# A change to a kernel

A Trainium2 kernel in raw Bass. Each change is traced through the code before it is run; then its result is given, and at the end why.

## The inputs

From the reference program:

~~~python
kernel_name = 'mk_gnn_preln_d1_gnn_r8_7d2c9c'
~~~

The reference program's inputs, by name, type and shape:

~~~text
x: float32 [6250, 128]
src: int32 [100000]
dst: int32 [100000]
edge_type_8: int32 [100000]
node_type_8: int32 [6250]
L0_gnn_Wk: float32 [2, 8, 128, 128]
L0_gnn_Wq: float32 [2, 8, 128, 128]
L0_gnn_Wv: float32 [2, 8, 128, 128]
L0_gnn_Wa: float32 [2, 8, 128, 128]
L0_gnn_pri: float32 [2, 8, 8]
L0_gnn_Watt: float32 [2, 8, 8, 16, 16]
L0_gnn_Wmsg: float32 [2, 8, 8, 16, 16]
L0_gnn_skip: float32 [2, 8]
L0_gnn_ln_g: float32 [2, 128]
L0_gnn_ln_b: float32 [2, 128]
L0_gnn_Wff: float32 [128, 128]
L0_gnn_bff: float32 [128]
~~~

## The kernel

This version passes the check below. Parts that the changes do not touch are left out, as marked.

~~~python
import concourse.bass as bass
from concourse import mybir
from contextlib import ExitStack
F32 = mybir.dt.float32
BF16 = mybir.dt.bfloat16
I32 = mybir.dt.int32
ALU = mybir.AluOpType
ACT = mybir.ActivationFunctionType
AX = mybir.AxisListType
P = 128
N = 6250
E = 100000
D = 128
H = 8
HS = D // H
TN = 8
# ... lines 17 to 22 left out
G = 14
GH = G * H
B = 56
U = 4
T = B * G
# ... lines 28 to 44 left out
def constants(nc, sb, sem, weights):
# ... lines 46 to 52 left out
    c["before"] = sb("before", [P, P])
    c["ones"] = sb("ones", [P, P])
    c["tile_mask"] = sb("tile_mask", [GH, G])
    c["head_of_row"] = sb("head_of_row", [GH, H])
# ... lines 57 to 59 left out
    c["number_i"], c["number"] = sb("number_i", [P, 1], I32), sb("number", [P, 1])
    made, copied = sem("constants_made"), sem("constants_copied")
    with nc.Block() as block:
        @block.sync
        def _(sp):
            sp.wait_ge(cleared, 2 * L)
            with nc.allow_non_contiguous_dma(reason="small weights, once"):
                for l in range(L):
# ... lines 68 to 72 left out
                    for hd in range(H):
                        sp.dma_start(c["pri"][l][hd * HS:(hd + 1) * HS, :],
                                     weights["pri"][l, hd:hd + 1, :].to_broadcast([HS, R])).then_inc(c["relations_in"], 16)
        @block.gpsimd
        def _(pool):
# ... lines 78 to 89 left out
            g.affine_select(out=c["tile_mask"][:, :], in_=one[0:GH, 0:G], compare_op=ALU.is_ge, fill=0.0,
# ... lines 91 to 97 left out
        def _(dve):
# ... lines 99 to 102 left out
            nc.vector.tensor_copy(c["number"][:, :], c["number_i"][:, :]).then_inc(copied, 1)
            nc.vector.tensor_copy(c["row"][:, :], c["type_iota_i"][:, :]).then_inc(copied, 1)
            nc.vector.tensor_copy(c["type_iota"][:, :], c["type_iota_i"][:, 0:TN]).then_inc(copied, 1)
            nc.vector.tensor_reduce(c["head_of_row"][:, :],
                                    c["ident"][0:GH, 0:GH].rearrange("p (g h) -> p h g", h=H),
                                    axis=AX.X, op=ALU.add).then_inc(copied, 1)
    return c
def edge_lists(nc, sem, dst, src, etype, edge_dst, edge_key, unsorted):
# ... lines 111 to 114 left out
    with ExitStack() as st:
        sb = lambda n, s, d=F32: st.enter_context(nc.sbuf_tensor(n, s, d))
# ... lines 117 to 120 left out
        with nc.Block() as block:
# ... lines 122 to 135 left out
            def _(dve):
# ... lines 137 to 143 left out
                v.scalar_tensor_tensor(out=srcs[:, :], in0=srcs[:, :], scalar=float(R), in1=rels[:, :],
                                       op0=ALU.mult, op1=ALU.add).then_inc(keyed, 1)
# ... lines 146 to 156 left out
def edge_sort(nc, c, sem, edge_dst, edge_key, unsorted, slots):
    s = Signals(sem, "sort")
    C1, C2 = 10, 6
    with ExitStack() as st:
        sb = lambda n, sh, d=F32: st.enter_context(nc.sbuf_tensor(f"s_{n}", sh, d))
        dst, key = sb("dst", [P, T], I32), sb("key", [P, T], I32)
        dstf, number = sb("dstf", [P, T]), sb("number", [P, T])
        after, diag, same = sb("after", [P, P]), sb("diag", [P, P]), sb("same", [P, P])
        zero, count, run = sb("zero", [P, NT]), sb("count", [P, NT]), sb("run", [P, NT])
        col, rank, total, held, place = (sb(n, [P, 1]) for n in ("col", "rank", "total", "held", "place"))
# ... lines 167 to 175 left out
        with nc.Block() as block:
# ... lines 177 to 189 left out
            def _(dve):
                v = nc.vector
                def chain(at):
# ... lines 193 to 199 left out
                with where_unsorted(dve):
                    then = chain(0)
# ... lines 202 to 206 left out
                    with dve.Fori(0, T) as t:
                        dve.wait_ge(s["go"], t * 3 + 1)
                        then = chain(t * C1 + 4)
                        then(v.tensor_copy(col[:, :], dstf[:, bass.ds(t, 1)]))
                        then(v.tensor_copy(idx[:, :], dst[:, bass.ds(t, 1)]))
                        then(v.tensor_scalar(diag[:, :], c["ident"][:, :], col[:, 0:1], None, ALU.mult))
                        dve.wait_ge(s["pe"], t + 1)
                        then(v.tensor_scalar(same[:, :], ps[:, :], col[:, 0:1], None, ALU.is_equal))
                        then(v.reduce_sum(total[:, :], same[:, :], axis=AX.X))
                        then(v.tensor_tensor(same[:, :], same[:, :], after[:, :], ALU.mult))
# ... lines 217 to 219 left out
                        then(v.tensor_copy(number[:, bass.ds(t, 1)], rank[:, :]))
                        then(v.tensor_tensor(total[:, :], total[:, :], held[:, :], ALU.add), wait=False)
                    then = chain(4 + T * C1)
# ... lines 223 to 227 left out
                    with dve.Fori(0, T) as t:
                        dve.wait_ge(s["go"], (t + T) * 3 + 2)
                        then = chain(t * C2 + (4 + T * C1 + 3))
                        then(v.tensor_copy(idx[:, :], dst[:, bass.ds(t, 1)]))
                        then(v.tensor_copy(key_c[:, :], key[:, bass.ds(t, 1)]))
                        then(v.tensor_copy(rank[:, :], number[:, bass.ds(t, 1)]))
# ... lines 234 to 245 left out
                    nc.tensor.matmul(ps1[:, :], c["before"][:, :], run[:, NT - 1:NT], start=True, stop=True).then_inc(s["pe"], 1)
            @block.gpsimd
            def _(pool):
# ... lines 249 to 252 left out
                with where_unsorted(pool):
                    pool.wait_ge(s["slots"], 16)
                    ready()
                    with pool.Fori(0, T) as t:
# ... lines 257 to 261 left out
                        g.indirect_dma_start(out=slots[:, :], out_offset=at(idx), in_=total[:, :], in_offset=None).then_inc(s["put"], 16)
# ... lines 263 to 280 left out
def edge_tables(nc, c, sem, x, ntype, edge_dst, edge_key, tab, scratch):
    s = Signals(sem, "tables")
    with ExitStack() as st:
        sb = lambda n, sh, d=F32: st.enter_context(nc.sbuf_tensor(n, sh, d))
# ... lines 285 to 299 left out
        lrb = sb("e_lrb", [GH, B, P])
# ... lines 301 to 304 left out
        ends_, size, tiles_, upto, shift_ = (sb(f"e_{n}", [P, TN]) for n in ("ends", "size", "tiles", "upto", "shift"))
# ... lines 306 to 311 left out
        ps_before, ps_all = (st.enter_context(nc.psum_tensor(f"e_ps_{n}", [P, 512], F32)) for n in ("before", "all"))
# ... lines 313 to 317 left out
        with nc.Block() as block:
            @block.sync
            def _(sp):
# ... lines 321 to 324 left out
                sp.dma_start(scratch["rows"].rearrange("(p t) d -> p t d", t=TT), blank[:, :, :].to_broadcast([P, TT, XW])).then_inc(s["blanked"], 16)
                sp.dma_start(scratch["q"].rearrange("(p t) d -> p t d", t=NT), zero_q[:, :, :].to_broadcast([P, NT, D])).then_inc(s["blanked"], 16)
# ... lines 327 to 347 left out
                for to, of in ((tab["new"], scratch["new"]), (tab["pass"], scratch["pas"])):
                    sp.dma_start(to[:, :], of.rearrange("(p w) -> p w", p=1).to_broadcast([H, T])).then_inc(s["rows_in"], 16)
                rank_d = scratch["rank"].rearrange("(b g o e) -> g o b e", g=G, e=P, o=1)
                for g in range(G):
                    sp.dma_start(lrb[g * H:(g + 1) * H, :, :], rank_d[g].to_broadcast([H, B, P])).then_inc(s["lrb_in"], 16)
# ... lines 353 to 355 left out
            def _(dve):
# ... lines 357 to 378 left out
                then(v.tensor_tensor(r3, c3, c3[:, :, 0:1].to_broadcast([Q, K7, P]), ALU.subtract))
                then(v.tensor_scalar(new_f[:, :], s3[:, :, 0], -BIG, None, ALU.mult))
                v.tensor_copy(rank_b[:, :], rank[:, :]).then_inc(s["rank16"], 1)
                did(v.scalar_tensor_tensor(out=pas_f[:, :], in0=r3[:, :, P - 1], scalar=-BIG, in1=new_f[:, :],
                                           op0=ALU.mult, op1=ALU.add))
# ... lines 384 to 390 left out
                def by_kind():
# ... lines 392 to 396 left out
                    def per_kind(a):
                        return a[:, :].rearrange("p (k o) -> p k o", o=1).to_broadcast([P, TN, NT])
                    flat = lambda a: a[:, :, :].rearrange("p k t -> p (k t)")
                    then(v.tensor_tensor(one_of[:, :, :], nt_i[:, :].rearrange("p (o t) -> p o t", o=1).to_broadcast([P, TN, NT]),
# ... lines 401 to 411 left out
                    then(v.tensor_tensor_scan(upto[:, :], tiles_[:, :], tiles_[:, :], 0.0, ALU.add, ALU.max))
                    then(v.tensor_tensor(shift_[:, :], upto[:, :], tiles_[:, :], ALU.subtract))
                    then(v.scalar_tensor_tensor(out=shift_[:, :], in0=shift_[:, :], scalar=float(P), in1=ends_[:, :], op0=ALU.mult, op1=ALU.subtract))
# ... lines 415 to 418 left out
                    then(v.tensor_tensor(order["at"][:, :, :], order["at"][:, :, :], one_of[:, :, :], ALU.mult))
                    then(v.reduce_sum(place[:, :], order["at"][:, :, :].rearrange("p k t -> p t k"), axis=AX.X))
                    then(v.tensor_scalar(astray[:, :], nt_i[:, :], float(TN), AWAY, ALU.is_equal, ALU.mult))
# ... lines 422 to 425 left out
                    then(v.tensor_tensor(reached[:, :, :], tile_n[:, :].rearrange("p (t o) -> p t o", o=1).to_broadcast([P, TT, TN]),
                                         upto[:, :].rearrange("p (o k) -> p o k", o=1).to_broadcast([P, TT, TN]), ALU.is_ge))
# ... lines 428 to 430 left out
                    then(v.tensor_tensor(tab["type"][:, :, :], kind[:, :].rearrange("p (t o) -> p t o", o=1).to_broadcast([P, TT, TN]),
                                         c["type_iota"][:, :].rearrange("p (o k) -> p o k", o=1).to_broadcast([P, TT, TN]), ALU.is_equal))
                def hots(b, u, i):
                    if i is not None:
                        dve.wait_ge(s["counted"], b - 1)
                    v.tensor_tensor(hot_lo[u][:, :, :], row_b[:, :].rearrange("p (o e) -> p o e", o=1).to_broadcast([P, G, P]),
                                    lo_t[:, bass.ds(b * G, G)].rearrange("p (g o) -> p g o", o=1).to_broadcast([P, G, P]),
# ... lines 438 to 456 left out
                then(v.tensor_tensor(pre[:, :], pre[:, :], has[:, :], ALU.mult))
# ... lines 458 to 464 left out
                did(v.tensor_scalar(tab["seam"][:, :, 1:P], tab["seam"][:, :, 1:P], -BIG, None, ALU.mult))
                dve.wait_ge(s["rows_in"], 48)
                then(v.tensor_scalar(tab["through"][:, :], tab["pass"][:, :], 0.0, None, ALU.is_equal))
                did(v.tensor_scalar(tab["apart"][:, :], tab["through"][:, :], -1.0, 1.0, ALU.mult, ALU.add))
# ... lines 469 to 513 left out
            def _(pool):
# ... lines 515 to 525 left out
                def offsets(b, u, i):
                    if i is not None:
                        pool.wait_ge(s["hot_hi"], b - 1)
                    g.tensor_tensor(off_hi[u][:, :, :], row_b[:, 0:NT].rearrange("p (o e) -> p o e", o=1).to_broadcast([P, G, NT]),
                                    hi_t[:, bass.ds(b * G, G)].rearrange("p (g o) -> p g o", o=1).to_broadcast([P, G, NT]),
# ... lines 531 to 544 left out
def node_stage(nc, c, s, own, spent, l, tab, scratch, acc, weights, out):
# ... lines 546 to 555 left out
        before = l if signals is not ag_in else l - 1
# ... lines 557 to 560 left out
    with ExitStack() as st:
        sb = lambda n, sh, d=F32: st.enter_context(nc.sbuf_tensor(f"n{l}_{n}", sh, d))
# ... lines 563 to 603 left out
        with nc.Block(no_gpsimd_drain=True) as block:
# ... lines 605 to 628 left out
            def _(dve):
                v = nc.vector
                regs = {n: [dve.alloc_register(f"dve_{n}{l}_{k}") for k in range(4)] for n in ("kind", "kind_a")}
                if not first:
# ... lines 633 to 641 left out
                    v.tensor_tensor(by_type[:, :, :], tab["type"][:, :, :],
                                    skip[:, :].rearrange("p (o t) -> p o t", o=1).to_broadcast([P, TT, TN]), ALU.mult).then_inc(s["by_type"], 1)
# ... lines 644 to 648 left out
                if not last:
                    dve.wait_ge(c["relations_in"], 16 * 3 * H * L)
                    v.tensor_scalar(pri[:, :], pri[:, :], float(HS) ** -0.5, None, ALU.mult).then_inc(s["pri"], 1)
                    dve.wait_ge(s["pri"], 1)
                    v.tensor_tensor(bd[0][:, :, :], bd[0][:, :, :],
                                    pri[:, :].rearrange("p (r o) -> p r o", o=1).to_broadcast([P, R, 2 * HS]),
                                    ALU.mult).then_inc(s["built"], 1)
# ... lines 656 to 673 left out
                def residual(i):
                    dve.wait_ge(rows_in[i // TL], 16)
                    v.tensor_tensor(h[:, i, :], h[:, i, :], gain_in[:, :], ALU.mult).then_inc(s["h_gain"], 1)
# ... lines 677 to 686 left out
                def mix(i):
                    u = i % 2
                    dve.wait_ge(s["differ"], i + 1)
                    v.scalar_tensor_tensor(out=h[:, i, :], in0=act_out[u][:, :], scalar=al[:, i:i + 1], in1=h[:, i, :],
                                           op0=ALU.mult, op1=ALU.add).then_inc(s["mix"], 1)
# ... lines 692 to 710 left out
                def inverses(k):
                    four = slice(4 * k, 4 * k + 4)
                    dve.wait_ge(s["root"], k + 1)
                    v.reciprocal(rstd[:, four], var[:, four]).then_inc(s["rstd"], 1)
                    if first:
                        dve.wait_ge(s["rstd"], k + 1)
                        v.scalar_tensor_tensor(out=off[:, four], in0=mean_var[:, four, 0], scalar=-1.0, in1=rstd[:, four],
                                               op0=ALU.mult, op1=ALU.mult).then_inc(s["off"], 1)
                def normalise(i):
# ... lines 720 to 724 left out
                    v.tensor_scalar(norm[i % NQ][:, :], h[:, i, :], mean_var[:, i, 0:1], rstd[:, i:i + 1],
                                    ALU.subtract, ALU.mult).then_inc(s["norm"], 1)
# ... lines 727 to 776 left out
            def _(act):
# ... lines 778 to 780 left out
                if not first:
                    load(skip[:, :], weights["skip"][l - 1:l, :].to_broadcast([P, TN]), s["w_small"])
# ... lines 783 to 786 left out
                if last:
                    load(gain_in[:, :], weights["ln_g"][l - 2:l - 1, :].to_broadcast([P, D]), s["w_small"])
                    load(shift_in[:, :], weights["ln_b"][l - 2:l - 1, :].to_broadcast([P, D]), s["w_small"])
                    load(bff[:, :], weights["bff"].rearrange("(o d) -> o d", o=1).to_broadcast([P, D]), s["w_small"])
# ... lines 791 to 927 left out
                        pe.wait_ge(s["y"], i)
                    t.matmul(ps_out[:, 0:D], ht[i % 2][:, :], wff[:, :], start=True, stop=True).then_inc(s["y_ps"], 1)
                def step(i):
                    if real(i) and not last:
                        relate(i)
                    if real(i + 1):
                        turn_rows(i + 1)
                    if real(i + 7) and not first:
                        linear(i + 7)
                    if real(i + 1):
                        if last:
                            finish(i + 1)
                        else:
                            project(i + 1)
                    if real(i + 8) and not first:
                        turn_sums(i + 8)
                over(step)
            @block.gpsimd
            def _(pool):
                g = nc.gpsimd
                at = lambda ap, i: bass.IndirectOffsetOnAxis(ap=ap[:, i:i + 1], axis=0)
                def gather(i):
                    if i == 0:
                        pool.wait_ge(s["blank"], AG)
                        for u in range(4):
                            pool.wait_ge(a_out[u], 16 * len(range(u, GROUPS, 4)))
                    if i >= AG:
                        pool.wait_ge(s["ag_ps"], i - AG + 1)
                    g.indirect_dma_start(out=ag[i % AG][:, :], out_offset=None, in_=scratch["agg"][:, :], in_offset=at(tab["slot"], i),
                                         bounds_check=NP - 1, oob_is_err=False).then_inc(ag_in[i % AG], 16)
                def put_q(i):
                    if first and i % TL == 0:
                        pool.wait_ge(s["index"], 2 * (i // TL + 1))
                    pool.wait_ge(s["q_sb"], i + 1)
                    g.indirect_dma_start(out=scratch["q"][:, :], out_offset=at(tab["slot"], i), in_=q_sb[i % NQ][:, :], in_offset=None,
                                         bounds_check=NP - 1, oob_is_err=False).then_inc(q_put[i % NQ], 16)
                def put_kv(i):
                    pool.wait_ge(s["kv_a"], 2 * i + 2)
                    pool.wait_ge(s["kv_v"], 2 * i + 2)
                    g.indirect_dma_start(out=scratch["kv"].rearrange("(n r) d -> n (r d)", r=R), out_offset=at(tab["id"], i),
                                         in_=kv[i % KV][:, :, :, :].rearrange("p r a d -> p (r a d)"), in_offset=None,
                                         bounds_check=N - 1, oob_is_err=False).then_inc(kv_put[i % KV], 16)
                def put_out(i):
                    pool.wait_ge(s["y"], i + 1)
                    g.indirect_dma_start(out=out[:, :], out_offset=at(tab["id"], i), in_=y[i % NQ][:, :], in_offset=None,
                                         bounds_check=N - 1, oob_is_err=False).then_inc(q_put[i % NQ], 16)
                if not first:
                    for i in range(AG - 1):
                        gather(i)
                def step(i):
                    if real(i + 7 + AG) and not first:
                        gather(i + 7 + AG)
                    if real(i + 1) and not last:
                        put_q(i + 1)
                    if real(i):
                        if last:
                            put_out(i)
                        else:
                            put_kv(i)
                over(step)
                for u in range(NQ):
                    pool.wait_ge(q_put[u], count(q_put, u, len(range(u, TT, NQ))))
                if not last:
                    for u in range(KV):
                        pool.wait_ge(kv_put[u], count(kv_put, u, len(range(u, TT, KV))))
def edge_stage(nc, c, s, rows_in, spent, l, tab, scratch, acc):
    q_in = [s[f"q_in{u}"] for u in range(2)]
    ranks_in = [s[f"ranks_in{u}"] for u in range(2)]
    EARLY = 8
    FOUR = 4
    NF = -(-G // FOUR)
    AHEAD = 2 * U
    fours = [range(FOUR * k, min(G, FOUR * (k + 1))) for k in range(NF)]
    with ExitStack() as st:
        sb = lambda n, sh, d=F32: st.enter_context(nc.sbuf_tensor(f"g{l}_{n}", sh, d))
        pb = lambda n, sh: st.enter_context(nc.psum_tensor(f"g{l}_{n}", sh, F32))
        ids = [sb(f"ids{u}", [P, U * G], I32) for u in range(2)]
        rows = [sb(f"rows{j}", [P, G, 2 * D]) for j in range(U)]
        qw = [sb(f"qw{u}", [P, G, D]) for u in range(2)]
        rank_row = [sb(f"rank_row{u}", [P, G * P], BF16) for u in range(2)]
# ... lines 1008 to 1014 stand in the diff
        below, grown, part, share = (sb(n, [H, 2, G]) for n in ("below", "grown", "part", "share"))
        whole = sb("whole", [H, G])
        seam = sb("seam", [GH, P + 1], BF16)
        same = sb("same", [GH, P + 1], BF16)
        scale = [sb(f"scale{u}", [P, 2, G]) for u in range(2)]
        gained = [sb(f"gained{u}", [P, 1]) for u in range(2)]
        ps_q = [pb(f"ps_q{u}", [P, FOUR, D]) for u in range(2)]
        ps_hot = [pb(f"ps_hot{u}", [P, FOUR, P]) for u in range(2)]
# ... lines 1023 to 1028 stand in the diff
            for j in range(U):
                body(0, j, j)
            with engine.Fori(1, count // U) as i:
                for j in range(U):
                    body(i, j, i * U + j)
            if after:
                after()
        def in_flight(i, j, b):
            whole_ = isinstance(b, int)
            return tuple(None if whole_ and not 0 <= b - n < B else (b - n, (j - n) % U) for n in range(3))
        def early(b, n):
            return isinstance(b, int) and b < n
        def windows(engine, regs, b, g):
            if g % 4 == 0:
                engine.reg_load(regs, tab["w0"][0:1, bass.ds(b * NB + g, 4)])
            return engine.snap(regs[g % 4], min_val=0, max_val=N)
        with nc.Block(no_gpsimd_drain=True) as block:
            @block.sync
            def _(sp):
                spent.clear(sp)
                regs = [sp.alloc_register(f"sp_window{l}_{k}") for k in range(4)]
                rank_d = scratch["rank16"].rearrange("(b o w) -> b o w", o=1, w=G * P)
                def ranks(b, u):
                    sp.dma_start(rank_row[u][:, :], rank_d[bass.ds(b, 1), :, :].rearrange("b o w -> (b o) w").to_broadcast([P, G * P])).then_inc(ranks_in[u], 16)
                def batch(i, j, b):
                    u = j % 2
                    if not early(b, 2):
                        sp.wait_ge(s["spread"], (b - 1) * NF)
                    for g in range(G):
                        w = windows(sp, regs, b, g)
                        sp.dma_start(qw[u][:, g, :], scratch["q"][bass.ds(w, P), :]).then_inc(q_in[u], 16)
                    if not early(b, 1):
                        sp.wait_ge(s["hot_t"], b)
                    ranks(b + 1, 1 - u)
                ranks(0, 0)
                over(sp, batch, None)
                sp.wait_ge(ranks_in[0], (B // 2 + 1) * 16)
            @block.gpsimd
            def _(pool):
                g_ = nc.gpsimd
                def number(first, u):
                    g_.tensor_copy(ids[u][:, :], tab["key"][:, bass.ds(first * G, U * G)]).then_inc(s["ids"], 1)
                def batch(b, j, half, turn):
                    for g in range(G):
                        if g % FOUR == 0 and not early(b, U):
                            pool.wait_ge(s["sums"], (b - U) * NF + g // FOUR + 1)
                            pool.sem_inc(s["go"], 1)
                        if g == EARLY and j == U - 1:
                            number(b + 1, 1 - half)
                        if g == 0 and j == 0:
                            pool.wait_ge(s["ids"], turn + 1)
                            pool.sem_inc(s["go"], 1)
                        g_.indirect_dma_start(out=rows[j][:, g, :], out_offset=None, in_=scratch["kv"][:, :],
                                              in_offset=bass.IndirectOffsetOnAxis(ap=ids[half][:, j * G + g:j * G + g + 1], axis=0)).then_inc(rows_in[2 * j + (g >= EARLY)], 16)
                def eight(first, turn):
                    for n in range(AHEAD):
                        batch(first + n, n % U, n // U, turn + n // U)
                number(0, 0)
                eight(0, 0)
                with pool.Fori(1, B // AHEAD) as i:
                    eight(i * AHEAD, i * 2)
                pool.wait_ge(s["ids"], B // U + 1)
            @block.vector
            def _(dve):
                v = nc.vector
                def one_hot(b, u, turn):
                    dve.wait_ge(ranks_in[u], turn * 16)
# ... lines 1096 to 1102 stand in the diff
                    if k == 0:
                        dve.wait_ge(rows_in[2 * j], (i + 1) * 16 * EARLY)
                    if k * FOUR == EARLY:
                        dve.wait_ge(rows_in[2 * j + 1], (i + 1) * 16 * (G - EARLY))
                    half = rows[j][:, four[0]:four[-1] + 1, 0:D]
                    dve.wait_ge(s["spread"], b * NF + k + 1)
                    v.tensor_tensor(half, half, ps_q[k % 2][:, 0:len(four), :], ALU.mult).then_inc(s["prod"], 1)
                def scores(j, b):
                    dve.wait_ge(s["prod"], b * NF + NF)
                    v.reduce_sum(score[:, :, :], rows[j][:, :, 0:D].rearrange("p g (h d) -> p g h d", h=H),
                                 axis=AX.X).then_inc(s["score"], 1)
                def of_tiles(a):
                    return c["tile_mask"][:, :].rearrange("p (o g) -> p o g", o=1).to_broadcast([GH, 2, G]), \
                        a[:, 0:P:P - 1].rearrange("p (a o) -> p a o", o=1).to_broadcast([GH, 2, G])
                def own_maxima(b):
                    dve.wait_ge(s["score_t"], b + 1)
                    dve.wait_ge(s["flags"], 2 * b + 2)
                    v.tensor_tensor_scan(fwd[:, :], seam[:, 0:P], score_t, -BIG, ALU.add, ALU.max).then_inc(s["chain"], 1)
                    dve.wait_ge(s["chain"], b * CHAIN + 1)
                    v.tensor_tensor_scan(top[:, ::-1], seam[:, 1:P + 1][:, ::-1], fwd[:, ::-1], -BIG, ALU.add, ALU.max).then_inc(s["chain"], 1)
                    dve.wait_ge(s["chain"], b * CHAIN + 2)
                    v.tensor_tensor(shifted[:, :], score_t, top[:, :], ALU.subtract).then_inc(s["shifted"], 1)
                    mask, two = of_tiles(top)
                    v.tensor_tensor(ends[:, 0:2, :], mask, two, ALU.mult).then_inc(s["ends"], 1)
                def own_shares(b):
                    dve.wait_ge(s["exp_t"], b + 1)
                    v.tensor_tensor_scan(upto[:, :], same[:, 0:P], exp_t[:, :], 0.0, ALU.mult, ALU.add).then_inc(s["chain"], 1)
                    dve.wait_ge(s["chain"], b * CHAIN + 3)
                    v.tensor_tensor_scan(total[:, ::-1], seam[:, 1:P + 1][:, ::-1], upto[:, ::-1], -BIG, ALU.add, ALU.max).then_inc(s["chain"], 1)
# ... lines 1132 to 1140 stand in the diff
                                         tops[:, bass.ds(b * G, 1)], ALU.add, ALU.max).then_inc(s["chain"], 1)
                    dve.wait_ge(s["chain"], b * CHAIN + 6)
                    v.tensor_tensor(before[:, :], tops[:, bass.ds(b * G, G)], tab["new"][:, bass.ds(b * G, G)], ALU.add).then_inc(s["chain"], 1)
                    dve.wait_ge(s["chain"], b * CHAIN + 7)
                    v.tensor_tensor(joint[:, :], before[:, :], first_top, ALU.max).then_inc(s["chain"], 1)
                    dve.wait_ge(s["chain"], b * CHAIN + 8)
                    v.tensor_tensor(below[:, 1, :], first_top, joint[:, :], ALU.subtract).then_inc(s["below"], 1)
                    v.tensor_tensor(below[:, 0, :], before[:, :], joint[:, :], ALU.subtract).then_inc(s["below"], 1)
                def joined_sums(b):
                    dve.wait_ge(s["grown"], b + 1)
                    v.tensor_tensor(coeff[:, :], grown[:, 0, :], tab["through"][:, bass.ds(b * G, G)], ALU.mult).then_inc(s["chain"], 1)
                    v.tensor_tensor(add[:, :], grown[:, 1, :], tab["apart"][:, bass.ds(b * G, G)], ALU.max).then_inc(s["chain"], 1)
                    v.tensor_tensor(part[:, 1, :], grown[:, 1, :], first_sum, ALU.mult).then_inc(s["chain"], 1)
                    dve.wait_ge(s["chain"], b * CHAIN + 10)
                    v.tensor_tensor(add[:, :], add[:, :], last_sum, ALU.mult).then_inc(s["chain"], 1)
                    dve.wait_ge(s["chain"], b * CHAIN + 12)
                    v.tensor_tensor_scan(sums_of[:, bass.ds(b * G + 1, G)], coeff[:, :], add[:, :], sums_of[:, bass.ds(b * G, 1)],
                                         ALU.mult, ALU.add).then_inc(s["chain"], 1)
                    dve.wait_ge(s["chain"], b * CHAIN + 13)
                    v.tensor_tensor(part[:, 0, :], grown[:, 0, :], sums_of[:, bass.ds(b * G, G)], ALU.mult).then_inc(s["chain"], 1)
                    dve.wait_ge(s["chain"], b * CHAIN + 14)
                    v.tensor_tensor(whole[:, :], part[:, 0, :], part[:, 1, :], ALU.add).then_inc(s["chain"], 1)
                    dve.wait_ge(s["chain"], b * CHAIN + 15)
                    v.reciprocal(whole[:, :], whole[:, :]).then_inc(s["chain"], 1)
                    dve.wait_ge(s["chain"], b * CHAIN + 16)
                    v.tensor_tensor(share[:, :, :], part[:, :, :], whole[:, :].rearrange("p (o g) -> p o g", o=1).to_broadcast([H, 2, G]),
                                    ALU.mult).then_inc(s["share"], 1)
                def messages(b, j):
                    dve.wait_ge(s["alpha_ps"], b + 1)
                    half = rows[j][:, :, D:2 * D].rearrange("p g (h d) -> p g h d", h=H)
                    v.tensor_tensor(half, half, alpha_ps.rearrange("p (g h o) -> p g h o", h=H, o=1).to_broadcast([P, G, H, HS]),
                                    ALU.mult).then_inc(s["message"], 1)
                def step(i, j, b):
                    new, mid, old = in_flight(i, j, b)
                    if new:
                        products(i, j, b, 0)
                    if mid:
                        own_maxima(mid[0])
                    if new:
                        products(i, j, b, 1)
                    if new and in_flight(i, j + 1, b + 1)[0]:
                        one_hot(b + 1, (j + 1) % 2, i * 2 + (j + 1) // 2 + 1)
                    if mid:
                        own_shares(mid[0])
                    if new:
                        products(i, j, b, 2)
                    if mid:
                        joined_tops(mid[0])
                    if new:
                        products(i, j, b, 3)
                    if mid:
                        messages(*mid)
                        joined_sums(mid[0])
                    if new:
                        scores(j, b)
# ... lines 1196 to 1203 stand in the diff
                over(dve, step, end, B - U)
            @block.scalar
            def _(act):
                a = nc.scalar
                regs = [act.alloc_register(f"act_window{l}_{k}") for k in range(4)]
                def means(b, j, k, tiles):
                    for g in tiles:
                        w = windows(act, regs, b, g)
# ... lines 1212 to 1218 stand in the diff
                                     scale=scale[j % 2][:, 1, g:g + 1]).then_inc(s["gained"], 1)
                        if not (early(b, 1) and g == 0):
                            act.wait_ge(s["copied"], b * G + g)
                        a.activation(acc[:, bass.ds(w + 1, P - 1)], ps_sum[k % 2][:, g % FOUR, 1:P], ACT.Copy).then_inc(s["copied"], 1)
                        act.wait_ge(s["gained"], b * G + g + 1)
                        if not (early(b, 1) and g == 0):
                            act.wait_ge(s["joined"], b * G + g)
                        at = acc[:, bass.ds(w, 1)]
                        a.activation(at, at, ACT.Identity, scale=scale[j % 2][:, 0, g:g + 1], bias=gained[g % 2][:, :]).then_inc(s["joined"], 1)
                def turned(b, j, k):
                    four = fours[k]
                    act.wait_ge(s["turned_ps"], b * NF + k + 1)
                    a.activation(hot[j][:, four[0]:four[-1] + 1, :], ps_hot[k % 2][:, 0:len(four), :], ACT.Copy).then_inc(s["turned"], 1)
                def flags(b):
                    if not early(b, 1):
                        act.wait_ge(s["alpha"], b)
                    of_batch = tab["seam"][:, bass.ds(b, 1), :].rearrange("p o e -> p (o e)")
                    a.activation(seam[:, :], of_batch, ACT.Copy).then_inc(s["flags"], 1)
                    a.activation(same[:, :], of_batch, ACT.Relu, bias=c["ones"][0:GH, 0:1]).then_inc(s["flags"], 1)
                def step(i, j, b):
                    new, mid, old = in_flight(i, j, b)
                    if mid:
                        act.wait_ge(s["shifted"], mid[0] + 1)
                        a.activation(exp_t[:, :], shifted[:, :], ACT.Exp).then_inc(s["exp_t"], 1)
                    if old:
                        means(*old, 0, fours[0])
                    if new:
                        turned(b, j, 0)
                    if old:
                        means(*old, 1, fours[1])
                    if mid:
                        act.wait_ge(s["below"], 2 * mid[0] + 2)
                        a.activation(grown[:, :, :], below[:, :, :], ACT.Exp).then_inc(s["grown"], 1)
                    if new:
                        turned(b, j, 1)
                    if old:
                        means(*old, 2, fours[2])
                    if new:
                        turned(b, j, 2)
                    if mid:
                        act.wait_ge(s["scale_ps"], mid[0] + 1)
                        a.activation(scale[mid[1] % 2][:, :, :], scale_ps.rearrange("p (a g) -> p a g", a=2), ACT.Copy).then_inc(s["scale_sb"], 1)
                    if old:
                        means(*old, 3, fours[3])
                    if new:
                        turned(b, j, 3)
                        flags(b)
                def end():
                    for n in range(2):
                        step(B // U, n, B + n)
                over(act, step, end)
                act.wait_ge(s["joined"], T)
            @block.tensor
            def _(pe):
                t = nc.tensor
                def sums(b, j, k):
                    if k == 0:
                        pe.wait_ge(s["message"], b + 1)
                        pe.wait_ge(s["turned"], (b + 1) * NF)
                    if not (early(b, 1) and k < 2):
                        pe.wait_ge(s["joined"], b * G + fours[k - 2][-1] + 1 if k >= 2 else (b - 1) * G + fours[k + 2][-1] + 1)
                    for g in fours[k]:
                        ins = t.matmul(ps_sum[k % 2][:, g % FOUR, :], rows[j][:, g, D:2 * D], hot[j][:, g, :], start=True, stop=True)
                    ins.then_inc(s["sums"], 1)
                def turn(b, j, k):
                    if not (early(b, 1) and k < 2):
                        pe.wait_ge(s["turned"], b * NF + k - 1)
                    for n, g in enumerate(fours[k]):
                        ins = t.transpose(ps_hot[k % 2][:, n, :], hot_t[j % 2][:, g, :], c["ident"][:, :])
                    ins.then_inc(s["turned_ps"], 1)
                def spread(i, j, b, k):
                    if k == 0:
                        pe.wait_ge(q_in[j % 2], (i * 2 + j // 2 + 1) * 16 * G)
                        pe.wait_ge(s["hot_t"], b + 1)
                    if not (early(b, 1) and k < 2):
                        pe.wait_ge(s["prod"], b * NF + k - 1)
                    for n, g in enumerate(fours[k]):
                        ins = t.matmul(ps_q[k % 2][:, n, :], hot_t[j % 2][:, g, :], qw[j % 2][:, g, :], start=True, stop=True)
                    ins.then_inc(s["spread"], 1)
                def step(i, j, b):
                    new, mid, old = in_flight(i, j, b)
                    if new:
                        spread(i, j, b, 0)
                        spread(i, j, b, 1)
                    if mid:
                        pe.wait_ge(s["score"], mid[0] + 1)
                        t.transpose(score_t, score[:, :, :].rearrange("p g h -> p (g h)"), c["ident"][:, :]).then_inc(s["score_t"], 1)
                    if old:
                        sums(*old, 0)
                    if new:
                        turn(b, j, 0)
                        spread(i, j, b, 2)
                    if old:
                        sums(*old, 1)
                    if new:
                        turn(b, j, 1)
                    if mid:
                        pe.wait_ge(s["ends"], 2 * mid[0] + 2)
                        t.matmul(ends_ps, c["head_of_row"][:, :], ends[:, :, :].rearrange("p a g -> p (a g)"), start=True, stop=True).then_inc(s["ends_ps"], 1)
                        pe.wait_ge(s["alpha"], mid[0] + 1)
                        t.transpose(alpha_ps, alpha[:, :], c["ident"][0:GH, 0:GH]).then_inc(s["alpha_ps"], 1)
                    if new:
                        spread(i, j, b, 3)
                    if old:
                        sums(*old, 2)
                    if new:
                        turn(b, j, 2)
                    if old:
                        sums(*old, 3)
                    if new:
                        turn(b, j, 3)
                    if mid:
                        pe.wait_ge(s["share"], mid[0] + 1)
                        t.matmul(scale_ps, c["head_of_feature"][:, :], share[:, :, :].rearrange("p a g -> p (a g)"), start=True, stop=True).then_inc(s["scale_ps"], 1)
                def end():
                    for n in range(2):
                        step(B // U, n, B + n)
                over(pe, step, end)
CHAIN = 16
def gnn(nc: bass.Bass, x, src, dst, edge_type_8, node_type_8, Wk, Wq, Wv, Wa, pri, Watt, Wmsg, skip, ln_g, ln_b,
        Wff, bff, out):
    weights = dict(Wk=Wk, Wq=Wq, Wv=Wv, Wa=Wa, pri=pri, Watt=Watt, Wmsg=Wmsg, skip=skip, ln_g=ln_g, ln_b=ln_b,
                   Wff=Wff, bff=bff)
    dram = lambda n, sh, d=F32: nc.dram_tensor(n, sh, d, kind="Internal").ap()
    edge_dst, edge_key = dram("edge_dst", [EP + 1], I32), dram("edge_key", [EP], I32)
    scratch = dict(w0=dram("window_starts", [B * NB], I32), rank=dram("edge_rank", [EP]), agg=dram("node_agg", [NP, D]), rank16=dram("edge_rank16", [EP + G * P], BF16), new=dram("tile_new", [T], BF16),
                   pas=dram("tile_pass", [T], BF16), rows=dram("node_rows", [TT * P, XW]), h=dram("node_h", [TT * P, D]),
                   q=dram("node_q", [NP, D]), kv=dram("node_kv", [N * R, 2 * D]))
    with ExitStack() as st:
        sb = lambda n, s, d=F32: st.enter_context(nc.sbuf_tensor(n, s, d))
        sem = lambda n: st.enter_context(nc.semaphore(n))
        c = constants(nc, sb, sem, weights)
        tab = dict(key=sb("edge_key_sb", [P, T + U * G], I32), tile_type=sb("tile_type", [1, TT], I32),
                   seam=sb("seam_flags", [GH, B, P + 1], BF16),
                   w0=sb("window_starts_sb", [1, B * NB], I32), new=sb("tile_new_sb", [H, T], BF16),
                   id=sb("node_id", [P, TT], I32), slot=sb("node_slot", [P, TT], I32), type=sb("node_type", [P, TT, TN]))
        tab["pass"], tab["through"], tab["apart"] = (sb(f"tile_{n}_sb", [H, T], BF16) for n in ("pass", "through", "apart"))
        unsorted = sb("unsorted", [1, 1], I32)
        edge_lists(nc, sem, dst, src, edge_type_8, edge_dst, edge_key, unsorted)
        edge_sort(nc, c, sem, edge_dst, edge_key, unsorted, dram("dst_slots", [NP, 1]))
        edge_tables(nc, c, sem, x, node_type_8, edge_dst, edge_key, tab, scratch)
        acc = sb("acc", [P, NP])
        own = lambda name, count: [sem(f"{name}{k}") for k in range(count)]
        put = dict(kv_put=own("nodes_kv_put", 3), q_put=own("nodes_q_put", 3), ag_in=own("nodes_ag_in", 4))
        nodes, edges = Signals(sem, "nodes"), Signals(sem, "edges")
        for l in range(L):
            node_stage(nc, c, nodes, put, edges, l, tab, scratch, acc, weights, out)
            edge_stage(nc, c, edges, own(f"edges{l}_rows_in", 2 * U), nodes, l, tab, scratch, acc)
        node_stage(nc, c, nodes, put, edges, L, tab, scratch, acc, weights, out)
_INS = ["x", "src", "dst", "edge_type_8", "node_type_8"] + ["L0_gnn_" + n for n in (
    "Wk", "Wq", "Wv", "Wa", "pri", "Watt", "Wmsg", "skip", "ln_g", "ln_b", "Wff", "bff")]
def kernel(**inputs):
    import numpy as _np
    import concourse.bacc as _bacc
    from concourse.bass_utils import run_bass_kernel_spmd as _run
    nc = _bacc.Bacc("TRN2", target_bir_lowering=False, num_devices=1)
    arrays, args = {}, []
    for name in _INS:
        a = _np.ascontiguousarray(inputs[name])
        arrays[f"in_{name}"] = a
        args.append(nc.dram_tensor(f"in_{name}", a.shape, mybir.dt.from_np(a.dtype), kind="ExternalInput").ap())
    out = nc.dram_tensor("out_nodes", (N, D), F32, kind="ExternalOutput").ap()
    gnn(nc, *args, out)
    r = _run(nc, [arrays], core_ids=[0])
    return r.results[0]["out_nodes"]
~~~

## The check

Each version is built for the chip and then run in the instruction-level simulator with its race detector on. The run must end, and the outputs must be finite and agree with the reference within bounds. A version can fail by a data race, a semaphore race, a deadlock, NaN or inf, wrong values, a read of memory that it has not written, or a refusal by the build. The simulator fills memory that was never written with NaN and refuses most reads of bytes that still belong to an earlier tile.

## Change 1, to the kernel above

~~~diff
--- before.py
+++ after.py
@@ -1008,7 +1008,7 @@
         hot_t = [sb(f"hot_t{u}", [P, G, P]) for u in range(2)]
         hot = [sb(f"hot{j}", [P, G, P]) for j in range(U)]
         score = sb("score", [P, G, H])
-        fwd, top, shifted, exp_t, upto, total, alpha = (sb(n, [GH, P]) for n in ("fwd", "top", "shifted", "exp_t", "upto", "total", "alpha"))
+        top, shifted, exp_t, total, alpha = (sb(n, [GH, P]) for n in ("top", "shifted", "exp_t", "total", "alpha"))
         ends = sb("ends", [GH, 4, G])
         tops, sums_of = sb("tops", [H, T + 1]), sb("sums_of", [H, T + 1])
         before, joint, coeff, add = (sb(n, [H, G]) for n in ("before", "joint", "coeff", "add"))
@@ -1023,6 +1023,8 @@
         ps_sum = [pb(f"ps_sum{u}", [P, FOUR, P]) for u in range(2)]
         ps_a, ps_b = pb("ps_a", [P, 512]), pb("ps_b", [P, 512])
         score_t, ends_ps = ps_a[0:GH, 0:P], ps_a[0:H, P:P + 4 * G]
+        fwd, upto, number_ps = ps_a[0:GH, 2 * P:3 * P], ps_a[0:GH, 3 * P:4 * P], ps_a[:, 2 * P - 1:2 * P]
+        inverse = fwd
         alpha_ps, scale_ps = ps_b[:, 0:GH], ps_b[:, P:P + 2 * G]
         first_top, last_top, first_sum, last_sum = (ends_ps[:, n * G:(n + 1) * G] for n in range(4))
         def over(engine, body, after, count=B):
@@ -1096,7 +1098,7 @@
                     if not early(b, 2):
                         dve.wait_ge(s["spread"], (b - 1) * NF)
                         dve.wait_ge(s["turned_ps"], (b - 1) * NF)
-                    v.tensor_scalar(hot_t[u][:, :, :].rearrange("p g e -> p (g e)"), rank_row[u][:, :], c["number"][:, 0:1], None,
+                    v.tensor_tensor(hot_t[u][:, :, :].rearrange("p g e -> p (g e)"), rank_row[u][:, :], number_ps.to_broadcast([P, G * P]),
                                     ALU.is_equal).then_inc(s["hot_t"], 1)
                 def products(i, j, b, k):
                     four = fours[k]
@@ -1132,9 +1134,9 @@
                     dve.wait_ge(s["chain"], b * CHAIN + 4)
                     mask, two = of_tiles(total)
                     v.tensor_tensor(ends[:, 2:4, :], mask, two, ALU.mult).then_inc(s["ends"], 1)
-                    v.reciprocal(upto[:, :], total[:, :]).then_inc(s["chain"], 1)
+                    v.reciprocal(inverse[:, :], total[:, :]).then_inc(s["chain"], 1)
                     dve.wait_ge(s["chain"], b * CHAIN + 5)
-                    v.tensor_tensor(alpha[:, :], exp_t[:, :], upto[:, :], ALU.mult).then_inc(s["alpha"], 1)
+                    v.tensor_tensor(alpha[:, :], exp_t[:, :], inverse[:, :], ALU.mult).then_inc(s["alpha"], 1)
                 def joined_tops(b):
                     dve.wait_ge(s["ends_ps"], b + 1)
                     v.tensor_tensor_scan(tops[:, bass.ds(b * G + 1, G)], tab["pass"][:, bass.ds(b * G, G)], last_top,
@@ -1196,8 +1198,9 @@
                 v.memset(acc[:, :], 0.0).then_inc(s["zeroed"], 1)
                 v.memset(tops[:, 0:1], -BIG).then_inc(s["zeroed"], 1)
                 v.memset(sums_of[:, 0:1], 0.0).then_inc(s["zeroed"], 1)
+                v.tensor_copy(number_ps, c["number"][:, :]).then_inc(s["zeroed"], 1)
+                dve.wait_ge(s["zeroed"], 4)
                 one_hot(0, 0, 1)
-                dve.wait_ge(s["zeroed"], 3)
                 def end():
                     for n in range(U + 1):
                         step(B // U - 1, n, B - U + n)
@@ -1212,7 +1215,7 @@
                         if g % FOUR == 0:
                             act.wait_ge(s["sums"], b * NF + k + 1)
                         if early(b, 1) and g == 0:
-                            act.wait_ge(s["zeroed"], 3)
+                            act.wait_ge(s["zeroed"], 4)
                         if not (early(b, 1) and g < 2):
                             act.wait_ge(s["joined"], b * G + g - 1)
                         a.activation(gained[g % 2][:, :], ps_sum[k % 2][:, g % FOUR, 0:1], ACT.Copy,
~~~

### Trace

1. The hunks, in order.
- Hunk 1: SBUF tiles `fwd` and `upto` (`[112, 128]`) are removed.
- Hunk 2: `fwd`, `upto` and `number_ps` become views of `ps_a`; `inverse` aliases `fwd`.
- Hunk 3: `one_hot` becomes `tensor_tensor` with `number_ps` broadcast to `[128, 1792]`.
- Hunk 4: the reciprocal goes to `inverse`, and `alpha` reads it.
- Hunk 5: one more `zeroed` increment; the wait rises to 4 and moves ahead of `one_hot(0, 0, 1)`.
- Hunk 6: ScalarE waits for `zeroed` 4.

2. Layout of `ps_a`. `[P, 512]` fp32 is 2048 bytes per partition, one bank's worth. Columns: `score_t` 0 to 127, `ends_ps` 128 to 183 (`4 * G` = 56), `number_ps` 255, `fwd` 256 to 383, `upto` 384 to 511. No two overlap, the last index is 511, and no PSUM is added.

3. Operand legality. The Trainium skill, "PSUM — Partial Sum Buffer", states that a VectorE instruction takes at most one tensor input from PSUM, and that VectorE writes there need a 4-byte dtype.
- Scan into `fwd`: `seam` SBUF, `score_t` PSUM. One.
- Scan into `top`: `seam` SBUF, `fwd` PSUM. One.
- Scan into `upto`: `same` and `exp_t` both SBUF, output fp32.
- Scan into `total`: `seam` SBUF, `upto` PSUM. One.
- `alpha`: `exp_t` SBUF, `inverse` PSUM. One.
- `one_hot`: `rank_row` SBUF bf16, `number_ps` PSUM. One; partition numbers 0 to 127 are compared by `is_equal` as before.
All new PSUM writes are fp32. The counts hold.

4. First writes. `number_ps` is written on all 128 partitions by the new `tensor_copy`, and `dve.wait_ge(s["zeroed"], 4)` stands before the first `one_hot`. Three memsets plus the copy give 4, all from VectorE, so 4 means all are complete; ScalarE's wait is met by the same four. `fwd` is written by the first scan, then `chain` `b * 16 + 1` guards its read. `upto` likewise with `b * 16 + 3`. `inverse` is read after `b * 16 + 5`. The same page says a `start=True` matmul clears bits over the bank, not data, so column 255 survives the writes to `score_t` and `ends_ps`.

5. Reuse on VectorE. The reciprocal overwrites `fwd`, last read by the scan into `top`; the wait for `chain` `b * 16 + 2` has passed by then. The next batch's scan overwrites `inverse`, last read by the `alpha` product of batch b. `own_maxima(b + 1)` waits for `flags` `2b + 4`, and `flags(b + 1)` waits for `alpha` `b + 1`. That closes it. `upto` of batch b + 1 is written after the wait for `chain` `b * 16 + 4`. The `chain` count per batch stays 16.

6. Sharing the bank with TensorE. The PSUM page says a TensorE write and a VectorE access on the same bank and quadrant collide even at disjoint columns. TensorE writes `ps_a` twice per step: the transpose to `score_t` (partitions 0 to 111) and the matmul to `ends_ps` (partitions 0 to 7, quadrant 0). Every VectorE access to `ps_a` must be ordered against both. VectorE order in step b, with m = b - 1: `products 0`, `own_maxima(m)`, `products 1`, `one_hot(b + 1)`, `own_shares(m)`, `products 2`, `joined_tops(m)`, `products 3`, `messages`, `joined_sums(m)`, `scores(b)`.

7. The transpose to `score_t` for batch m. It waits for `score` `m + 1`, incremented by the last VectorE instruction of step m. Accesses of step m: `fwd`, `upto` and `inverse` are complete through the `chain` waits up to `+16` and the `alpha` increment, which `messages` follows through `alpha_ps`. `one_hot(m + 1)` is followed by waited-on VectorE instructions when `mid` exists. Accesses of step m + 1 come after `dve.wait_ge(s["score_t"], b + 1)` in `own_maxima`. In step 0 there is no `mid`: `one_hot(1)` is followed by `products 2`, `3`, the wait for `prod` 4 and `scores(0)`, so it lies ahead of `score` 1 in VectorE's in-order queue. This side shows no overlap.

8. The matmul to `ends_ps` for batch m. It has `pe.wait_ge(s["ends"], 2 * mid[0] + 2)`. The second increment comes from `v.tensor_tensor(ends[:, 2:4, :], mask, two, ALU.mult)` in `own_shares`. Everything VectorE did before that line precedes the matmul: `one_hot(b + 1)`, and both scans, through the wait for `chain` `+4`. What follows that line? `v.reciprocal(inverse[:, :], total[:, :])`, a wait on `chain` `+5`, then the `alpha` product reading `inverse`. Both now touch `ps_a` columns 256 to 383, partitions 0 to 111, quadrant 0 included.

9. Is either ordered against the matmul? VectorE side: the wait for `ends_ps` `m + 1` stands in `joined_tops`, after both. TensorE side: `pe.wait_ge(s["alpha"], mid[0] + 1)` stands after the matmul. The earlier TensorE waits in the step need test with numbers, for b = 1, m = 0:
- `spread(1, 2)` waits `prod` 4 + 2 - 1 = 5, which is `products 0` of step 1.
- `turn(1, 1)` waits `turned` 4 + 1 - 1 = 4, ScalarE's last copy into `hot` of step 0.
- The transpose waits `score` 1.
None depends on the reciprocal. So at `ends` = 2 TensorE may write columns 128 to 183 while VectorE writes columns 256 to 383 of the same bank.

10. Middle and last trips. For b = 30, m = 29, `old` = 28: `sums(28, 0)` waits `message` 29 (step 29) and `turned` 116; `sums(28, 1)` waits `joined` `27 * 14 + 13 + 1` = 392, from step 29. `spread(30, 2)` waits `prod` 121. The matmul waits `ends` 60. Again nothing follows the reciprocal of batch 29. For b = 56, m = 55, `new` is absent and the matmul waits `ends` 112 with the same gap. In the passing version these two instructions used SBUF `upto`, so VectorE left `ps_a` alone between the `shifted` subtraction and `joined_tops`. The change puts two accesses into that window.

11. Deadlock. No wait is removed; the moved `zeroed` wait depends on VectorE's own four instructions. The lines that clear `zeroed` between layers are left out. No cycle appears in the printed lines.

12. Weighing. Operands are legal, first writes are covered, and values are unchanged if the accesses are kept apart. The fault found is the unordered pair in the bank of `ps_a`: the `ends_ps` matmul against the reciprocal into `inverse` and the `alpha` product that reads it. The missing order is present on every schedule, from batch 0 of layer 0, and both sides are released by the same `ends` increment. The bytes are disjoint, so detection rests on the check treating the bank as the unit, which it lists. The version is expected to fail by a PSUM bank conflict.

Verdict before the run: it fails with a data race (chance of passing: 17 in 100).

### Result

The version failed with a data race.

~~~text
PsumBankConflict: PSUM bank conflict (core 0): PE WRITE(g0_ps_a) and the earlier DVE WRITE(g0_ps_a) both use PSUM bank 6, partitions 0-31, and nothing orders them: the earlier instruction is DVE instruction #496 and engine PE is only synchronized with DVE instructions through #495.
Prior Instruction I-6843 : DVE Reciprocal out=[dt.float32@g0_ps_a_set+256:[[512, 112], [1, 128]]] in=[dt.float32@g0_total_set:[[128, 112], [1, 128]]]  update:S[edges_chain]++1
Current Instruction I-10575 :  PE Matmult wait:S[edges_ends]>=2 out=[dt.float32@g0_ps_a_set+128:[[512, 8], [1, 56]]] in=[dt.float32@g0_ends_set:[[56, 112], [1, 56]], dt.float32@head_of_row_set:[[8, 112], [1, 8]]] start_tensor_calc=True stop_tensor_calc=True tile_size=(128, 32) tile_position=(0, 0)  update:S[edges_ends_ps]++1
~~~

## Trying a fix

Steps 8 and 9 found this: DVE #496 is the reciprocal into `inverse`, while the `ends_ps` matmul's wait for `edges_ends` 2 covers only #495. The matmul needs VectorE's completion through the `alpha` product; the existing `alpha` wait, moved ahead, covers both accesses.

~~~diff
--- before.py
+++ after.py
@@ -1318,6 +1318,6 @@
                     if mid:
                         pe.wait_ge(s["ends"], 2 * mid[0] + 2)
+                        pe.wait_ge(s["alpha"], mid[0] + 1)
                         t.matmul(ends_ps, c["head_of_row"][:, :], ends[:, :, :].rearrange("p a g -> p (a g)"), start=True, stop=True).then_inc(s["ends_ps"], 1)
-                        pe.wait_ge(s["alpha"], mid[0] + 1)
                         t.transpose(alpha_ps, alpha[:, :], c["ident"][0:GH, 0:GH]).then_inc(s["alpha_ps"], 1)
                     if new:
~~~

`alpha` `m + 1` follows the reciprocal and its reader. VectorE's next access to `ps_a` is in `joined_tops`, behind `ends_ps`, so the bank is then free for the matmul. The `alpha` product does not depend on `ends_ps`, so no cycle arises, and no count or space changes. The risk left is a hidden fault at the layer change or in how column 255 survives the matmuls; the printed orders and the PSUM rule speak against both. Chance of passing: 90 in 100.

The patched version passed the check.

The run confirms that waiting for `alpha` before the `ends_ps` matmul closes the bank conflict and brings no deadlock in the simulator; the patched version was not run on a chip. The patch cures the fault. It gives up the overlap of that matmul with the reciprocal and the `alpha` product, and keeps every hunk of the change. Another place to mend is VectorE's side, with the second `ends` increment placed after the `alpha` product.

## Why change 1 failed

The rule comes from the Trainium skill, "PSUM — Partial Sum Buffer": two engines that access one bank and 32-partition quadrant at the same time collide even at disjoint columns. Before the change the reciprocal and the `alpha` product used SBUF `upto`, so the wait for `ends` alone was enough.

By the same page an overlap on the chip raises `PSUM_COLLISION` and mostly drops a colliding VectorE write (not run).

The trace in hindsight. Steps 8 and 9 decided it: they placed the reciprocal after the second `ends` increment and showed that no TensorE wait covers it. The first run settled the doubt left in step 12, whether the check takes the bank as the unit.

The waits and counts in steps 4, 5 and 9, and the wait values in step 10, hold against the code. Step 10 is false in "The change puts two accesses into that window": between the `shifted` subtraction and `joined_tops` the change also puts the read of `number_ps` by `one_hot` (where a next batch exists), the scan that writes `upto` and the scan that reads it. These come before the second `ends` increment, so only the reciprocal and the `alpha` product are left unordered against the matmul. Step 12 is false in "which it lists": the printed check names data races but not the bank as the unit, and only the message shows that. Step 12 is loose in "both sides are released by the same `ends` increment": only the matmul waits on `ends`, and the reciprocal follows that instruction in VectorE's queue with no wait.

The second access named, the `alpha` product's read of `inverse`, is ordered in the patched version by the same moved wait. Step 11 rested on left-out lines for clearing `zeroed`; the patched version ran to its end with the change's `zeroed` waits in place.

To carry over. When an SBUF scratch tile is moved into spare columns of a PSUM bank that a matmul also writes, list every VectorE or ScalarE access to the new view that shares a 32-partition quadrant with the matmul's output, and check that each lies before a semaphore increment on a compute instruction of its own engine (or on a drain) that the matmul waits on, directly or through another engine's wait, or after a wait on the matmul. Disjoint columns in one bank and quadrant give no protection.
